# A change to a kernel

A Trainium2 kernel in raw Bass. Each change is traced through the code before it is run; then its result is given, and at the end why.

## The inputs

From the reference program:

~~~python
kernel_name = 'mk_perceiver_d1_seqx_r2_6fbb17'
~~~

The reference program's inputs, by name, type and shape:

~~~text
x: float32 [4, 128, 512]
ctx_1024: float32 [4, 2048, 512]
L0_xattn_w_proj: float32 [512, 512]
L0_xattn_b_proj: float32 [512]
L0_attn_norm_w: float32 [512]
L0_attn_W_in: float32 [512, 192]
L0_attn_b_in: float32 [192]
L0_attn_W_x: float32 [64, 64]
L0_attn_b_x: float32 [64]
L0_attn_W_dt: float32 [64, 64]
L0_attn_b_dt: float32 [64]
L0_attn_W_out: float32 [64, 512]
L0_attn_b_out: float32 [512]
L0_ffn_gate_w: float32 [8, 512]
L0_ffn_gate_bias: float32 [8]
L0_ffn_w1: float32 [8, 512, 512]
L0_ffn_w3: float32 [8, 512, 512]
L0_ffn_w2: float32 [8, 512, 512]
L0_ffn_sw1: float32 [1024, 512]
L0_ffn_sw3: float32 [1024, 512]
L0_ffn_sw2: float32 [512, 1024]
~~~

## The kernel

This version passes the check below. Parts that the changes do not touch are left out, as marked.

~~~python
import concourse.bass as bass
from concourse import mybir
import numpy as np
F32 = mybir.dt.float32
I32 = mybir.dt.int32
F16 = mybir.dt.float16
U32 = mybir.dt.uint32
ALU = mybir.AluOpType
ACT = mybir.ActivationFunctionType
AX = mybir.AxisListType
P = 128
B = 4
D = 512
C = D // P
S = 2048
J = S // P
HD = 32
HG = P // HD
G = B * C
T = B * P
ST = 64
E = 8
K_TOP = 2
HS = J // 2
MB = HG * HG
KS = 3 * HD
KM = KS + 2
SC = float(HD) ** -0.5
EPS = 1e-5
WS = 16.0
NB = K_TOP * T // P + E - 1
NV = NB - E
STAGES = ([("shared", 0, it) for it in range(C)] + [("shared", 1, 0)] + [("block", k, 0) for k in range(NB)]
          + [("shared", 1, it) for it in range(1, C)])
FRONT = C + 1
STAGE_OF = {(kind, a, it): n for n, (kind, a, it) in enumerate(STAGES)}
def stage_of_block(k):
    return STAGE_OF["block", k, 0]
def seq_of_block(k):
    return 1 if k == 0 else k + 2
def seq_of_stage(n):
    kind, a, _ = STAGES[n]
    return seq_of_block(a) if kind == "block" else 2 * a
def home_of(q):
    return {0: 0, 1: 1, 2: 2}.get(q, (q - 1) % 2)
def splits_at(n):
    kind, k, it = STAGES[n]
    if kind == "shared":
        return {1: [(1, 0)], 2: [(1, 1), (2, 0)], 3: [(2, 1), (1, 2), (2, 2)], 4: [(3, 0)]}.get(n, [])
    return ([(seq_of_block(k + 1), m) for m in (1, 2) if k < NB - 1]
            + [(seq_of_block(k + 2), 0) for _ in range(1) if k + 2 < NB])
def build_program(nc, t, out):
    sb = nc.alloc_sbuf_tensor
    scoped = []
    def temp(name, shape, dt):
        h = nc.sbuf_tensor(name, shape, dt)
        scoped.append(h)
        return h.__enter__()
    x = sb("x_tok", [P, B, D], F32)
    xn = sb("xn", [P, B, D], F32)
    big = sb("ao_wproj", [P, 2 * B, D], F32)
    ao = big[:, 0:B, :].rearrange("p b (c n) -> p (b c) n", c=C)
    wproj = big[:, B:2 * B, :]
    yg = big
    xr = wproj.bitcast(F16)
    win = sb("win", [P, C, 4 * ST], F32)
    normw = sb("normw", [P, C], F32)
    biases = sb("biases", [P, 2, D], F32)
    bproj, bout, zero = biases[:, 0, :], biases[:, 1, :], biases[:, 0, :]
    wx = sb("wx", [P, 2 * ST], F32)
    wout = sb("wout", [P, D], F32)
    cols = sb("cols", [P, 4], F32)
    eps = sb("eps", [P, 2], F32)
    gwt = sb("gwt", [P, C, E], F32)
    gbias = sb("gbias", [P, B, E], F32)
# ... lines 76 to 81 left out
    idh = sb("idh", [P, P], F16)
# ... lines 83 to 85 left out
    lnv = sb("lnv", [P, 4, B], F32)
# ... lines 87 to 91 left out
    r1 = sb("r1", [P, 3, B], F32)
# ... lines 93 to 103 left out
    kh = temp("kh", [P, 2, HG, S // 4], F16)
    kl = temp("kl", [P, 2, HG, S // 4], F16)
    kstk = temp("kstk", [KM, 2, HG, HG, S // 4], F16)
    third = wst[0:KM, 1, :, :, :].rearrange("p m c n -> p (m c n)").bitcast(F16)[:, 0:HG * S]
    stacks = [kstk[:, 0, :, :, :], kstk[:, 1, :, :, :],
              third.rearrange("p (q a s) -> p q a s", q=HG, a=HG)]
# ... lines 110 to 113 left out
    q1 = temp("q1", [KS, 2, HG, P], F16)
# ... lines 115 to 149 left out
    xs_rows = nc.dram_tensor("xs_rows", (NB * P, 2 * D), F16, kind="Internal").ap()
    ys_rows = nc.dram_tensor("ys_rows", (NB * P, D), F32, kind="Internal").ap()
    xg, ye = x[:, 0:3, :].bitcast(F16), xn[:, 0:2, :]
    sil = win[:, :, :].rearrange("p (h c) n -> p h (c n)", h=2)
    bank = nc.alloc_psum_tensor("bank", [P, 8, 512], F32)
    def half_bank(n):
        return bank[:, n, :].bitcast(F16)
    sem = nc.alloc_semaphore
    consts = sem("consts_loaded")
    x_in = sem("x_loaded")
# ... lines 160 to 162 left out
    kt_in = [sem("kt_loaded_0"), sem("kt_loaded_1")]
    v_in = [sem("v_loaded_0"), sem("v_loaded_1")]
    k_rep = [[sem(f"k_stacked_{q}_{h}") for h in range(2)] for q in range(3)]
    split_hi = sem("split_hi")
    split_lo = sem("split_lo")
    lo_dve = sem("split_lo_by_vector")
# ... lines 169 to 171 left out
    ln1_var = sem("ln1_var")
    roots = sem("roots")
    xn_done = sem("xn_done")
    xb_done = sem("x_plus_b_proj")
    win_done = sem("win_scaled")
    xs_hi = sem("queries_high")
    xs_lo = sem("queries_low")
    qT_ready = sem("queries_transposed")
    q1_done = sem("queries_copied")
    sh_ready = sem("shifted_transposed")
    q2_done = sem("shifted_copied")
    m_ready = sem("max_ring_filled")
    m_taken = sem("max_ring_taken")
    mx_step = sem("max_step")
    st_done = sem("scores_ready")
# ... lines 187 to 254 left out
    MAXIMA = (range(4, 8), range(8, 12), range(12, MB), range(0, 4))
    def block_of(k):
        h, k = divmod(k, 2 * HG)
        return k // 2, 2 * h + k % 2
    def queries_of(j):
        q = xn[:, :, :].rearrange("p b (c n) -> p (b c) n", c=C)[:, j, :].rearrange("p (a d) -> p a d", a=HG)
        return q, xs[:, j % 2, :, :]
    def maxima_in(i, p):
        j = i + 1 + p // 3
        return [(j, k) for k in MAXIMA[p] if j < G]
    def scores_in(i, p):
        return [n for n in (HS * i + 2 * p + 2, HS * i + 2 * p + 3) if n < HS * G]
    CONSTS = [(wproj[:, :, :], "wproj"), (win[:, :, :], "win"), (normw[:, :], "normw"), (bproj[:, :], "bproj"),
# ... lines 268 to 270 left out
    blk = block.__enter__()
    def stack_rows(eng, j, h, src, rows):
        for row in rows:
            for q in (2 * h, 2 * h + 1):
                eng.dma_start(stacks[j % 3][row:row + HD, q, :, :],
                              src[q * HD:(q + 1) * HD, j % 2, :, :]).then_inc(k_rep[j % 3][h], 16)
    @blk.sync
    def _(sp):
        def load_k(j):
            if j >= 2:
                sp.wait_ge(split_lo, j - 1)
                sp.wait_ge(lo_dve, 2 * min(j // 2, 2))
            sp.dma_start(kt[:, j % 2, :, :], t["keysT"][j]).then_inc(kt_in[j % 2], 16)
        def load_v(j):
            if j >= 2:
                sp.wait_ge(pv_done, HS * (j - 1))
            sp.dma_start(v[:, j % 2, :, :], t["vals"][j]).then_inc(v_in[j % 2], 16)
        def copies(j, h, src, rows):
            stack_rows(sp, j, h, src, rows)
        def stack(j, h):
            sp.wait_ge(split_hi, 2 * j + 2)
            if j >= 3:
                sp.wait_ge(st_done, HS * (j - 3) + HS // 2 * (h + 1))
            copies(j, h, kh, (0, 2 * HD))
            sp.wait_ge(split_lo, j + 1)
            if j == 2:
                sp.wait_ge(lo_dve, 4)
            copies(j, h, kl, (HD,))
        sp.dma_start(x[:, 0, :], t["x"][:, 0, :]).then_inc(x0_in, 16)
        load_k(0)
        sp.dma_start(idh[:, :], t["idh"]).then_inc(id_in, 16)
        sp.dma_start(kstk[KS:KM, :, :, :, :].rearrange("k b q a s -> k (b q a s)"),
                     t["ones"].rearrange("k b a s -> k (b a s)")).then_inc(ones_in, 16)
        sp.dma_start(third[KS:KM, :], t["ones"][:, 0, :, :].rearrange("k a s -> k (a s)")).then_inc(ones_in, 16)
        sp.wait_ge(kt_in[0], 16)
        sp.dma_start(x[:, 1:B, :], t["x"][:, 1:B, :]).then_inc(x_in, 16)
        sp.wait_ge(split_hi, 2)
        copies(0, 0, kh, (0, 2 * HD))
        sp.wait_ge(lo_dve, 2)
        sp.wait_ge(split_lo, 1)
        copies(0, 0, kl, (HD,))
        copies(0, 1, kl, (HD,))
        load_k(1)
        load_v(0)
        stack(1, 0)
        load_k(2)
        stack(1, 1)
        load_k(3)
        load_v(1)
        stack(2, 0)
        stack(2, 1)
        for i in range(G):
            if i + 4 < G:
                load_k(i + 4)
            if 0 < i < G - 1:
                load_v(i + 1)
            if i + 3 < G:
                stack(i + 3, 0)
# ... lines 329 to 332 left out
            if i == G - 2:
                for m in range(3):
                    sp.dma_start(wst[:, 0, m, :, :], t["ffw"][0, m]).then_inc(w_in[0][m], 16)
        sp.wait_ge(st_done, HS * (G - 1))
        for m in range(3):
            sp.dma_start(wst[:, 1, m, :, :], t["ffw"][2, m]).then_inc(w_in[1][m], 16)
        sp.wait_ge(zero_set, 1)
        for k in range(NB):
            sp.dma_start(xs_rows[k * P:(k + 1) * P, :], zero[:, :].bitcast(F16)).then_inc(xs_zero, 16)
        def load_w(q, m, expert):
            sp.wait_ge(w_lo[m], q - 1)
            sp.dma_start(wst[:, q % 2, m, :, :], t["ffw"][expert, m]).then_inc(w_in[q % 2][m], 16)
# ... lines 345 to 354 left out
        def expert_of(k):
            return 2 + k if k < E else over[k - E] + 2
# ... lines 357 to 365 left out
    NC = 16 * len(CONSTS)
    @blk.scalar
    def _(act):
        def split_keys(j, h):
            heads = slice(h * HG // 2, (h + 1) * HG // 2)
            if h == 0:
                act.wait_ge(kt_in[j % 2], 16 * (j // 2 + 1))
                if j >= 2:
                    for half in range(2):
                        act.wait_ge(k_rep[(j - 2) % 3][half], 16 * 6 * ((j - 2) // 3 + 1))
            act.activation(kh[:, j % 2, heads, :].rearrange("p a s -> p (a s)"),
                           kt[:, j % 2, heads, :].rearrange("p a s -> p (a s)"), ACT.Copy).then_inc(split_hi, 1)
        def root(ready, count, b0, b1):
            act.wait_ge(ready, count)
            act.activation(lnv[:, 0, b0:b1], mv[:, b0:b1, 1], ACT.Sqrt, bias=eps[:, 0:1]).then_inc(roots, 1)
        def take_queries(j):
            act.wait_ge(qT_ready, j + 1)
            if j >= 2:
                act.wait_ge(m_ready, MB * (j - 1))
            act.activation(q1[:, j % 2, :, :], half_bank(6 + (j + 1) % 2)[0:KS, 512:1024]
                           .rearrange("k (a t) -> k a t", a=HG), ACT.Copy).then_inc(q1_done, 1)
        def take_shifted(j):
            act.wait_ge(sh_ready, j + 1)
            if j >= 2:
                act.wait_ge(st_done, HS * (j - 1))
            act.activation(q2[:, j % 2, :, :], half_bank(6 + j % 2)[0:KM, 512:1024]
                           .rearrange("k (a t) -> k a t", a=HG), ACT.Copy).then_inc(q2_done, 1)
        def queries_high(j):
            q, z = queries_of(j)
            act.wait_ge(xn_done, j // C + 1)
            if j >= 2:
                act.wait_ge(sh_ready, j - 1)
            act.activation(z[:, :, 0:2 * HD].rearrange("p a (r d) -> p a r d", r=2),
                           q.unsqueeze(2).broadcast_to([P, HG, 2, HD]), ACT.Copy).then_inc(xs_hi, 1)
        def exponent(n):
            act.wait_ge(st_done, n + 1)
            if n >= 4:
                act.wait_ge(pv_done, n - 3)
                act.wait_ge(add_done, n - 3)
            act.activation(pt[:, n % 4, :, :, :].rearrange("p j a t -> p (j a t)"),
                           bank[:, 2 * (n % 2):2 * (n % 2) + 2, :].rearrange("p j n -> p (j n)"),
                           ACT.Exp, scale=SC).then_inc(exp_done, 1)
        act.wait_ge(eps_set, 2)
        act.activation(r1[:, 0, 0:2], eps[:, :], ACT.Sqrt)
        for h in range(2):
            split_keys(0, h)
        root(ln1_var, 1, 0, 1)
        act.wait_ge(split_hi, 2)
        stack_rows(act, 0, 1, kh, (0, 2 * HD))
        queries_high(0)
        queries_high(1)
        take_queries(0)
        take_queries(1)
        root(ln1_var, B, 1, B)
        act.activation(r1[:, 1, 0:2], eps[:, :], ACT.Exp)
        for h in range(2):
            split_keys(1, h)
        take_shifted(0)
        exponent(0)
        exponent(1)
        queries_high(2)
        for i in range(G):
            for p in range(HS // 2):
                for n in scores_in(i, p):
                    exponent(n)
                if p == 1 and i + 2 < G:
                    take_queries(i + 2)
                if i == 0 and p < 2:
                    split_keys(2, p)
                if p in ((2, 3) if i == 0 else (0, 1)) and i + 3 < G:
                    split_keys(i + 3, p % 2)
                if p == 2 and i + 1 < G:
                    take_shifted(i + 1)
                if p == 3 and i + 3 < G:
                    queries_high(i + 3)
        def split_first(m):
            act.wait_ge(w_in[0][m], 16)
            act.activation(ws[:, 0, 0, m, :, :].rearrange("p c n -> p (c n)"),
                           wst[:, 0, m, :, :].rearrange("p c n -> p (c n)"), ACT.Copy, scale=WS).then_inc(w_hi[m], 1)
        def split_high(q, m):
            act.wait_ge(w_in[q % 2][m], 16 * (q // 2 + 1))
            if q >= 3:
                before = C - 1 if q == 3 else stage_of_block(q - 4)
                act.wait_ge((a_ready, b_ready, down_done)[m], before + 1)
            act.activation(ws[:, home_of(q), 0, m, :, :].rearrange("p c n -> p (c n)"),
                           wst[:, q % 2, m, :, :].rearrange("p c n -> p (c n)"), ACT.Copy, scale=WS)\
                .then_inc(w_hi[m], 1)
        def copy_high(b):
            act.wait_ge(h3T_ready, b + 1)
            act.activation(xh[:, :, b * P:(b + 1) * P], bank[:, b, :].rearrange("p (c n) -> p c n", c=C),
                           ACT.Copy).then_inc(xh_done, 1)
        def copy_normed(b):
            act.wait_ge(hnT_ready, b + 1)
            act.activation(hnT[:, :, b * P:(b + 1) * P], bank[:, 4 + b, :].rearrange("p (c n) -> p c n", c=C),
                           ACT.Copy).then_inc(hnT_act, 1)
        for b in range(B):
            root(ln2_var, b + 1, b, b + 1)
            act.activation(lnv[:, 1, b:b + 1], mv[:, b:b + 1, 1], ACT.Sqrt, bias=eps[:, 1:2],
                           scale=1.0 + 1e-8).then_inc(roots, 1)
            if b == 0:
                act.wait_ge(x1_done, 1)
# ... lines 467 to 469 left out
        act.wait_ge(consts, NC)
        act.activation(wo[:, 0, :], wout[:, :], ACT.Copy, scale=WS).then_inc(wo_hi, 1)
        copy_normed(B - 1)
        split_first(1)
# ... lines 474 to 489 left out
        for b in range(B):
            act.activation(xr[:, b, 0:D], xn[:, b, :], ACT.Copy).then_inc(xr_hi, 1)
        act.wait_ge(log_sub, 1)
        act.activation(lgs[:, 1, :, :], lgs[:, 0, :, :], ACT.Exp).then_inc(log_exp, 1)
        def silu(n):
            act.wait_ge(a_ready, n + 1)
            if n >= 2:
                act.wait_ge(mul_done, n - 1)
            act.activation(sil[:, n % 2, :], bank[:, 6 if n == 1 else 4, :], ACT.Silu, scale=1.0 / WS)\
                .then_inc(sil_done, 1)
        def hidden_high(n):
            act.wait_ge(mul_done, n + 1)
            if n >= 2:
                act.wait_ge(down_done, n - 1)
            act.activation(hh[:, n % 2, :], hf[:, n % 2, :], ACT.Copy).then_inc(h_hi, 1)
        def copy_out(k):
            act.wait_ge(down_done, stage_of_block(k) + 1)
            if k >= 2:
                act.wait_ge(y_st[k % 2], 16 * (k // 2))
            act.activation(ye[:, k % 2, :], bank[:, 7, :], ACT.Copy, scale=1.0 / WS).then_inc(ye_done, 1)
        for n, (kind, k, it) in enumerate(STAGES):
            todo = splits_at(n)
# ... lines 512 to 516 left out
                copy_out(STAGES[n - 1][1])
            for q, m in todo[1:]:
                split_high(q, m)
    @blk.gpsimd
    def _(pool):
        def split_keys(j, a):
            if a % 2 == 0 or j in (0, 2):
                pool.wait_ge(split_hi, 2 * j + a // 2 + 1)
            low = pool.tensor_tensor(kl[:, j % 2, a, :], kt[:, j % 2, a, :], kh[:, j % 2, a, :], ALU.subtract)
            if a == HG - 1:
                low.then_inc(split_lo, 1)
        pool.memset(eps[:, 0:1], EPS).then_inc(eps_set, 1)
        pool.memset(eps[:, 1:2], EPS * 1e-8).then_inc(eps_set, 1)
        pool.memset(ones[:, :], 1.0).then_inc(ones_set, 1)
        pool.memset(one[:, :], 1.0).then_inc(one_set, 1)
        pool.memset(trih[:, 1, :], 1.0).then_inc(one_set, 1)
        def queries_low(j):
            q, z = queries_of(j)
            pool.wait_ge(xs_hi, j + 1)
            pool.tensor_tensor(z[:, :, 2 * HD:KS], q, z[:, :, 0:HD], ALU.subtract).then_inc(xs_lo, 1)
        split_keys(0, HG - 1)
        queries_low(0)
        queries_low(1)
        for a in range(HG):
            split_keys(1, a)
        queries_low(2)
        def pair_sum(n):
            pool.wait_ge(exp_done, n + 1)
            if n >= 4:
                pool.wait_ge(den_done, n - 3)
            pool.tensor_tensor(ps2[:, n % 4, :, :], pt[:, n % 4, 0, :, :], pt[:, n % 4, 1, :, :], ALU.add)\
                .then_inc(add_done, 1)
        def add_bias():
            pool.wait_ge(xn_done, B)
            pool.wait_ge(consts, NC)
            for b in range(B):
                pool.tensor_tensor(x[:, b, :], x[:, b, :], bproj[:, :], ALU.add).then_inc(xb_done, 1)
        for i in range(G):
            for hs in range(HS):
                pair_sum(HS * i + hs)
                if i == 0 and hs == 4:
                    split_keys(2, HG - 1)
                if hs in ((5, 7) if i == 0 else (3, 5)) and i + 3 < G:
                    for a in ((0, 1) if hs == (5 if i == 0 else 3) else (2, 3)):
                        split_keys(i + 3, a)
                if hs == HS - 1 and i + 3 < G:
                    queries_low(i + 3)
        add_bias()
        pool.wait_ge(xb_done, B)
        pool.memset(zero[:, :], 0.0).then_inc(zero_set, 1)
        for b in range(B):
            pool.wait_ge(x1_done, b + 1)
# ... lines 569 to 573 left out
        for b in range(B):
            pool.wait_ge(xr_hi, b + 1)
            pool.tensor_tensor(xr[:, b, D:2 * D], xn[:, b, :], xr[:, b, 0:D], ALU.subtract).then_inc(xr_lo, 1)
        def load_x(k):
            if k >= 3:
                pool.wait_ge(xt_ready, k - 2)
            pool.dma_start(xg[:, k % 3, :], xs_rows[k * P:(k + 1) * P, :]).then_inc(xg_in[k % 3], 16)
        def store_y(k):
            pool.wait_ge(ye_done, k + 1)
            pool.dma_start(ys_rows[k * P:(k + 1) * P, :], ye[:, k % 2, :]).then_inc(y_st[k % 2], 16)
# ... lines 584 to 606 left out
    def _(dve):
        links = [0]
        def link(ins):
            links[0] += 1
            ins.then_inc(chain, 1)
            dve.wait_ge(chain, links[0])
        def stats(src, b, done):
            link(dve.bn_stats(st6[:, b, :], src[:, b, :]))
            dve.bn_aggr(mv[:, b, :], st6[:, b, :]).then_inc(done, 1)
        def take_max(j, k):
            a, q = block_of(k)
            dve.wait_ge(m_ready, MB * j + k + 1)
            dve.tensor_reduce(mx[:, a, q:q + 1], bank[:, 4 + k % 2, :], AX.X, ALU.max).then_inc(m_taken, 1)
        def shift(j):
            dve.wait_ge(m_taken, MB * (j + 1))
            z = xs[:, j % 2, :, :]
            dve.tensor_reduce(z[:, :, KS:KS + 1], mx[:, :, :], AX.X, ALU.max, negate=True).then_inc(mx_step, 1)
            dve.tensor_reduce(negm[:, :, 0:1], mx[:, :, :], AX.X, ALU.max, negate=True).then_inc(mx_step, 1)
            dve.wait_ge(mx_step, 4 * j + 1)
            dve.tensor_reduce(negm[:, :, 1:2], z[:, :, KS:KS + 1], AX.X, ALU.max, negate=True).then_inc(mx_step, 1)
            dve.wait_ge(mx_step, 4 * j + 3)
            with nc.allow_low_precision(reason="the sum of two terms is exact and rounded once"):
                dve.tensor_reduce(z[:, :, KS + 1:KM], negm[:, :, :], AX.X, ALU.add).then_inc(mx_step, 1)
        def invert(i):
            dve.wait_ge(den_done, HS * (i + 1))
            if i > 0:
                dve.wait_ge(o_free, i)
            dve.reciprocal(rden[:, :], bank[:, 6 + i % 2, P:2 * P]).then_inc(o_rd, 1)
        def divide(i):
            dve.wait_ge(o_rd, i + 1)
            dve.tensor_tensor(ao[:, i, :], bank[:, 6 + i % 2, 0:P], rden[:, :], ALU.mult).then_inc(o_free, 1)
        def first_norm(b0, b1):
            for b in range(b0, b1):
                stats(x, b, ln1_var)
        def first_normed(b):
            dve.tensor_scalar(xn[:, b, :], x[:, b, :], mv[:, b, 0:1], lnv[:, 2, b:b + 1], ALU.subtract,
                              ALU.mult).then_inc(xn_done, 1)
        dve.wait_ge(x0_in, 16)
        first_norm(0, 1)
        def low_parts(j, h):
            dve.wait_ge(split_hi, 2 * j + h + 1)
            heads = (slice(0, 2), slice(2, 3))[h]
            dve.tensor_tensor(kl[:, j % 2, heads, :], kt[:, j % 2, heads, :], kh[:, j % 2, heads, :], ALU.subtract)\
                .then_inc(lo_dve, 1)
        low_parts(0, 0)
        low_parts(0, 1)
        dve.wait_ge(roots, 1)
        link(dve.reciprocal(lnv[:, 2, 0:1], lnv[:, 0, 0:1]))
        first_normed(0)
        dve.wait_ge(xn_done, 1)
        dve.wait_ge(x_in, 16)
        first_norm(1, B)
        for k in range(0, MB, 2):
            a, q = block_of(k)
            dve.wait_ge(m_ready, k + 2)
            pair = 2 * (k // 2 % 3)
            dve.tensor_reduce(mx[:, a, q:q + 2], bank[:, pair:pair + 2, :], AX.X, ALU.max).then_inc(m_taken, 2)
        shift(0)
        for j, k in maxima_in(-1, 3):
            take_max(j, k)
        dve.wait_ge(roots, 2)
        link(dve.reciprocal(lnv[:, 2, 1:B], lnv[:, 0, 1:B]))
        def scale_win():
            dve.wait_ge(consts, NC)
            for c in range(C):
                dve.tensor_scalar(win[:, c, :], win[:, c, :], normw[:, c:c + 1], None, ALU.mult)\
                    .then_inc(win_done, 1)
        for i in range(G):
            if i == G - 1:
                scale_win()
            for p in range(HS // 2):
                for j, k in maxima_in(i, p):
                    take_max(j, k)
                if p == 0 and i > 0:
                    invert(i - 1)
                    divide(i - 1)
                if p == 1 and i in (1, 5, 9):
                    first_normed(i // C + 1)
                if p == 2 and i + 1 < G:
                    shift(i + 1)
                if p in (1, 2) and i == 0:
                    low_parts(2, p - 1)
        invert(G - 1)
        divide(G - 1)
        def split_low(q, m):
            dve.wait_ge(w_hi[m], q + 1)
            dve.scalar_tensor_tensor(ws[:, home_of(q), 1, m, :, :].rearrange("p c n -> p (c n)"),
                                     wst[:, q % 2, m, :, :].rearrange("p c n -> p (c n)"), WS,
                                     ws[:, home_of(q), 0, m, :, :].rearrange("p c n -> p (c n)"),
                                     ALU.mult, ALU.subtract).then_inc(w_lo[m], 1)
        dve.wait_ge(xb_done, B)
        for b in range(B):
# ... lines 699 to 701 left out
            stats(x1, b, ln2_var)
            dve.wait_ge(roots, 4 + 2 * b)
            link(dve.reciprocal(lnv[:, 2:4, b:b + 1], lnv[:, 0:2, b:b + 1]))
            dve.tensor_scalar(hn[:, b, :], x1[:, b, :], mv[:, b, 0:1], lnv[:, 3, b:b + 1], ALU.subtract, ALU.mult)\
# ... lines 706 to 710 left out
        link(dve.tensor_tensor_scan(upper[:, :], one[:, :], idf[:, :], 0.0, ALU.mult, ALU.add))
        dve.tensor_tensor(trih[:, 0, :], upper[:, :], idf[:, :], ALU.subtract).then_inc(tri_done, 1)
        dve.wait_ge(wo_hi, 1)
        dve.scalar_tensor_tensor(wo[:, 1, :], wout[:, :], WS, wo[:, 0, :], ALU.mult, ALU.subtract).then_inc(wo_lo, 1)
        link(dve.tensor_copy(gwh[:, :, 0:E], gwt[:, :, :]))
        dve.tensor_tensor(gwh[:, :, E:2 * E], gwt[:, :, :], gwh[:, :, 0:E], ALU.subtract).then_inc(gw_split, 1)
        split_low(0, 0)
        split_low(0, 1)
# ... lines 719 to 733 left out
        def third_norm(b):
            dve.wait_ge(roots, 11 + b)
            link(dve.reciprocal(lnv[:, 2, b:b + 1], lnv[:, 0, b:b + 1]))
            dve.tensor_scalar(xn[:, b, :], x2[:, b, :], mv[:, b, 0:1], lnv[:, 2, b:b + 1], ALU.subtract,
                              ALU.mult).then_inc(h3_done, 1)
        def split_tokens(b):
            dve.wait_ge(xh_done, b + 1)
            dve.tensor_tensor(xl[:, :, b * P:(b + 1) * P], bank[:, b, :].rearrange("p (c n) -> p c n", c=C),
                              xh[:, :, b * P:(b + 1) * P], ALU.subtract).then_inc(xl_done, 1)
        for b in range(B):
            dve.wait_ge(scan_out, b + 1)
# ... lines 745 to 758 left out
        def over_e(col):
            return r1[:, col, :].unsqueeze(2).broadcast_to([P, B, E])
        link(dve.tensor_reduce(r1[:, 0, :], lg, AX.X, ALU.max))
        dve.tensor_tensor(lgs[:, 0, :, :], lg, over_e(0), ALU.subtract).then_inc(log_sub, 1)
        def choose_experts():
            dve.wait_ge(log_exp, 1)
# ... lines 765 to 781 left out
            def per_token(row):
                return row.unsqueeze(1).broadcast_to([P, B, E])
# ... lines 784 to 800 left out
        def place_overflow():
            order = iota[:, 0:NV]
            link(dve.tensor_tensor(exb[:, :, :], ex[:, 4, :].unsqueeze(1).broadcast_to([P, NV, E]),
                                   order.unsqueeze(2).broadcast_to([P, NV, E]), ALU.is_le))
            link(dve.tensor_reduce(exo[:, :], exb[:, :, :], AX.X, ALU.add))
            dve.tensor_scalar(exi[:, :], exo[:, :], float(E - 1), None, ALU.min).then_inc(ove_ready, 1)
            for k in range(K_TOP):
                last = dve.tensor_tensor(rk[:, k, :, :], lgs[:, 2, :, :], oneh[:, k, :, :], ALU.mult)
            link(last)
            link(dve.tensor_reduce(gk[:, :, :], rk[:, 0:2, :, :], AX.X, ALU.add))
        def gated(n):
            dve.wait_ge(sil_done, n + 1)
            dve.wait_ge(b_ready, n + 1)
            dve.scalar_tensor_tensor(hf[:, n % 2, :], bank[:, 7 if n == 1 else 5, :], 1.0 / WS, sil[:, n % 2, :],
                                     ALU.mult, ALU.mult).then_inc(mul_done, 1)
        def hidden_low(n):
            dve.wait_ge(h_hi, n + 1)
            dve.tensor_tensor(hl[:, n % 2, :], hf[:, n % 2, :], hh[:, n % 2, :], ALU.subtract).then_inc(h_lo, 1)
        def slots(k):
            dve.wait_ge(xt_ready, k + 1)
            if k >= 2:
                dve.wait_ge(b_ready, stage_of_block(k - 2) + 1)
            dve.tensor_copy(xt[:, k % 2, :, :], half_bank(6).rearrange("p (c n) -> p c n", c=2 * C)).then_inc(xt_done, 1)
        choose_experts()
        def combine(b):
            dve.wait_ge(yg_in[b], 16 * K_TOP)
            link(dve.scalar_tensor_tensor(x2[:, b, :], yg[:, K_TOP * b, :], gk[:, 0, b:b + 1], x2[:, b, :], ALU.mult,
                                          ALU.add))
            link(dve.scalar_tensor_tensor(x2[:, b, :], yg[:, K_TOP * b + 1, :], gk[:, 1, b:b + 1], x2[:, b, :],
                                          ALU.mult, ALU.add))
        def finish(b):
            dve.wait_ge(y_ready, b + 1)
            dve.scalar_tensor_tensor(x1[:, b, :], bank[:, b, :], 1.0 / WS, x2[:, b, :], ALU.mult, ALU.add)\
                .then_inc(x3_done, 1)
# ... lines 835 to 858 left out
        for b in range(1, B):
            combine(b)
            finish(b - 1)
        finish(B - 1)
    @blk.tensor
    def _(pe):
        def queries(j):
            pe.wait_ge(xs_lo, j + 1)
            if j >= 3:
                pe.wait_ge(o_free, j - 2)
            for a in range(HG):
                mm = pe.transpose(half_bank(6 + (j + 1) % 2)[0:KS, 512 + a * P:512 + (a + 1) * P],
                                  xs[:, j % 2, a, 0:KS], idh[:, :])
            mm.then_inc(qT_ready, 1)
        def max_scores(j, k):
            a, q = block_of(k)
            if k == 0:
                pe.wait_ge(q1_done, j + 1)
            if k % (2 * HG) == 0:
                pe.wait_ge(k_rep[j % 3][k // (2 * HG)], 16 * 6 * (j // 3 + 1))
            if j > 0:
                pe.wait_ge(m_taken, MB * j + k - 1)
            elif k >= 6 and k % 2 == 0:
                pe.wait_ge(m_taken, k - 4)
            home = 4 + k % 2 if j > 0 else k % 6
            pe.matmul(bank[:, home, :], q1[:, j % 2, a, :], stacks[j % 3][0:KS, q, a, :],
                      start=True, stop=True).then_inc(m_ready, 1)
        def shifted(j):
            pe.wait_ge(mx_step, 4 * j + 4)
            pe.wait_ge(q1_done, min(j + 2, G))
            for a in range(HG):
                mm = pe.transpose(half_bank(6 + j % 2)[0:KM, 512 + a * P:512 + (a + 1) * P], xs[:, j % 2, a, :],
                                  idh[:, :])
            mm.then_inc(sh_ready, 1)
        def scores(n):
            i, hs = divmod(n, HS)
            if hs == 0:
                pe.wait_ge(q2_done, i + 1)
            if n >= 2:
                pe.wait_ge(exp_done, n - 1)
            for j in range(2):
                tile = 2 * hs + j
                for a in range(HG):
                    mm = pe.matmul(bank[:, 2 * (n % 2) + j, a * P:(a + 1) * P],
                                   stacks[i % 3][:, tile // 4, a, tile % 4 * P:(tile % 4 + 1) * P], q2[:, i % 2, a, :],
                                   start=True, stop=True)
            mm.then_inc(st_done, 1)
# ... lines 906 to 919 left out
        def denominators(n):
            i, hs = divmod(n, HS)
            pe.wait_ge(add_done, n + 1)
            for a in range(HG):
                mm = pe.matmul(bank[a * HD:(a + 1) * HD, 6 + i % 2, P:2 * P], ones[:, :], ps2[:, n % 4, a, :],
                               start=False, stop=(hs == HS - 1), skip_group_check=True)
            mm.then_inc(den_done, 1)
        pe.wait_ge(ones_set, 1)
        pe.wait_ge(id_in, 16)
        queries(0)
        queries(1)
        for k in range(MB):
            max_scores(0, k)
        shifted(0)
        def first_products(i, p):
            tenants = maxima_in(i, p)
            for a, n in enumerate(scores_in(i, p)):
                for j, k in tenants[a:a + 1]:
                    max_scores(j, k)
                if p == 1 and a == 1 and i + 2 < G:
                    queries(i + 2)
                scores(n)
            for j, k in tenants[2:]:
                max_scores(j, k)
        def second_products(i, p):
            done = [HS * i + 2 * p, HS * i + 2 * p + 1]
            for n in (done[0] - 2, done[1] - 2):
                if n >= 0:
                    denominators(n)
            for n in done:
                values(n)
        pe.wait_ge(ones_in, 32)
        scores(0)
        scores(1)
        for j, k in maxima_in(-1, 3):
            max_scores(j, k)
        for i in range(G):
            for p in range(3):
                first_products(i, p)
                second_products(i, p)
            if i + 1 < G:
                shifted(i + 1)
            tenants = maxima_in(i, 3)
            for j, k in tenants[0:2]:
                max_scores(j, k)
            second_products(i, 3)
            for a, n in enumerate(scores_in(i, 3)):
                scores(n)
                for j, k in tenants[2 + a:3 + a]:
                    max_scores(j, k)
        denominators(HS * G - 2)
        denominators(HS * G - 1)
        pe.wait_ge(consts, NC)
        pe.wait_ge(exp_done, HS * G)
        def project(b):
            pe.wait_ge(o_free, C * (b + 1))
            for c in range(C):
                mm = pe.matmul(bank[:, b, :], ao[:, C * b + c, :], wproj[:, c, :], start=(c == 0), stop=(c == C - 1))
            mm.then_inc(proj_done, 1)
        def transpose_normed(b):
            pe.wait_ge(hn_done, b + 1)
            for c in range(C):
                mm = pe.transpose(bank[:, 4 + b, c * P:(c + 1) * P], hn[:, b, c * P:(c + 1) * P], idf[:, :])
            mm.then_inc(hnT_ready, 1)
        def scan_in(b0, b1, n, columns, ready):
            pe.wait_ge(hnT_act, b1)
            part = slice(b0 * P, b1 * P)
            for c in range(C):
                mm = pe.matmul(bank[:, n, part], win[:, c, columns], hnT[:, c, part], start=(c == 0),
                               stop=(c == C - 1))
            mm.then_inc(ready, 1)
        UZ, GG = slice(0, 2 * ST), slice(2 * ST, 4 * ST)
# ... lines 992 to 1007 left out
        pe.wait_ge(uz_done, 1)
        pe.matmul(bank[:, 2, :], wx[ST:2 * ST, :], uz[ST:2 * ST, :], start=True, stop=True).then_inc(dt_ready, 1)
        pe.matmul(bank[:, 3, :], wx[0:ST, :], uz[0:ST, :], start=True, stop=True).then_inc(ut_ready, 1)
        scan_in(2, B, 1, GG, g_ready)
        pe.wait_ge(wo_lo, 1)
        for b in range(B):
# ... lines 1014 to 1016 left out
            mm.then_inc(scan_out, 1)
        def up(n, it, tokens=slice(0, T), last=True, parts=range(2)):
            part = slice(it * P, (it + 1) * P)
            home = home_of(seq_of_stage(n))
# ... lines 1021 to 1044 left out
        def transpose_slots(k):
            pe.wait_ge(xg_in[k % 3], 16 * (k // 3 + 1))
            pe.wait_ge(xt_done, k) if k else pe.wait_ge(mul_done, 2)
            for c in range(2 * C):
                mm = pe.transpose(half_bank(6)[:, c * P:(c + 1) * P], xg[:, k % 3, c * P:(c + 1) * P], idh[:, :])
            mm.then_inc(xt_ready, 1)
        def transpose_tokens(b):
            pe.wait_ge(h3_done, b + 1)
            for c in range(C):
                mm = pe.transpose(bank[:, b, c * P:(c + 1) * P], xn[:, b, c * P:(c + 1) * P], idf[:, :])
            mm.then_inc(h3T_ready, 1)
        FIRST, SECOND = slice(0, T // 2), slice(T // 2, T)
# ... lines 1057 to 1089 left out
        def down(n):
# ... lines 1091 to 1094 left out
            if kind == "shared":
# ... lines 1096 to 1107 left out
                return
            pe.wait_ge(ye_done, k) if k else pe.wait_ge(mul_done, 2)
            for it in range(C):
                part = slice(it * P, (it + 1) * P)
# ... lines 1112 to 1119 left out
        for n, (kind, k, it) in enumerate(STAGES):
            if n < 2:
                continue
            pe.wait_ge(mul_done, n if n > 2 else 1)
            if kind == "shared":
                up(n, it)
# ... lines 1126 to 1139 left out
def kernel(**inputs):
# ... lines 1141 to 1144 left out
    def rows(w):
        w = w.reshape(*w.shape[:-2], w.shape[-2] // P, P, w.shape[-1])
        return np.moveaxis(w, -2, -3)
    def spread(row):
        return np.broadcast_to(row, (P, *row.shape))
# ... lines 1150 to 1181 left out
    for name, arr in arrays.items():
        arr = np.ascontiguousarray(arr)
        feed[f"in_{name}"] = arr
        aps[name] = nc.dram_tensor(f"in_{name}", arr.shape, mybir.dt.from_np(arr.dtype), kind="ExternalInput").ap()
    out = nc.dram_tensor("out_0", (B, P, D), F32, kind="ExternalOutput").ap()
# ... lines 1187 to 1190 left out
~~~

## The check

Each version is built for the chip and then run in the instruction-level simulator with its race detector on. The run must end, and the outputs must be finite and agree with the reference within bounds. A version can fail by a data race, a semaphore race, a deadlock, NaN or inf, wrong values, a read of memory that it has not written, or a refusal by the build. The simulator fills memory that was never written with NaN and refuses most reads of bytes that still belong to an earlier tile. The race detector takes semaphore waits and drains, with what follows from them, as order. Queue order serves between TensorE's matmuls and transposes, except in the row-tile case below; on another engine it does not order a compute instruction's write after an earlier compute instruction's read, whatever the distance. It also counts as data races, when nothing orders them, two engines on one PSUM bank and 32-partition quadrant, reads included; two matmuls from different row tiles of one tiling mode into one bank and quadrant; and two Pool instructions in which different Q7 cores both read or both write the same 16 partitions, the cores being counted from each operand's start partition. A wait on an engine's compute instruction covers its earlier compute instructions. Most reads of SBUF or PSUM bytes last written under another tensor's name are refused, padding included.

## Change 1, to the kernel above

~~~diff
--- before.py
+++ after.py
@@ -30,6 +30,7 @@
 WS = 16.0
 NB = K_TOP * T // P + E - 1
 NV = NB - E
+ROWS = 3
 STAGES = ([("shared", 0, it) for it in range(C)] + [("shared", 1, 0)] + [("block", k, 0) for k in range(NB)]
           + [("shared", 1, it) for it in range(1, C)])
 FRONT = C + 1
@@ -63,6 +64,8 @@
     wproj = big[:, B:2 * B, :]
     yg = big
     xr = wproj.bitcast(F16)
+    wide = wproj.bitcast(F16).rearrange("p n (a z c) -> p n a z c", a=HG, z=2)
+    zw, q0 = wide[:, 0:2, :, :, :], wide[:, 2:4, :, :, :]
     win = sb("win", [P, C, 4 * ST], F32)
     normw = sb("normw", [P, C], F32)
     biases = sb("biases", [P, 2, D], F32)
@@ -176,6 +179,11 @@
     win_done = sem("win_scaled")
     xs_hi = sem("queries_high")
     xs_lo = sem("queries_low")
+    wide_hi = sem("wide_queries_high")
+    wide_lo = sem("wide_queries_low")
+    wide_lo0 = sem("wide_queries_low_by_vector")
+    wq_ready = sem("wide_queries_transposed")
+    wq_done = sem("wide_queries_copied")
     qT_ready = sem("queries_transposed")
     q1_done = sem("queries_copied")
     sh_ready = sem("shifted_transposed")
@@ -278,8 +286,9 @@
     def _(sp):
         def load_k(j):
             if j >= 2:
-                sp.wait_ge(split_lo, j - 1)
-                sp.wait_ge(lo_dve, 2 * min(j // 2, 2))
+                sp.wait_ge(lo_dve, 2 if j < 4 else 4)
+                if j > 2:
+                    sp.wait_ge(split_lo, j - 2)
             sp.dma_start(kt[:, j % 2, :, :], t["keysT"][j]).then_inc(kt_in[j % 2], 16)
         def load_v(j):
             if j >= 2:
@@ -292,31 +301,27 @@
             if j >= 3:
                 sp.wait_ge(st_done, HS * (j - 3) + HS // 2 * (h + 1))
             copies(j, h, kh, (0, 2 * HD))
-            sp.wait_ge(split_lo, j + 1)
-            if j == 2:
-                sp.wait_ge(lo_dve, 4)
+            if j > 0:
+                sp.wait_ge(split_lo, j)
+            if j in (0, 2):
+                sp.wait_ge(lo_dve, 2 if j == 0 else 4)
             copies(j, h, kl, (HD,))
         sp.dma_start(x[:, 0, :], t["x"][:, 0, :]).then_inc(x0_in, 16)
         load_k(0)
         sp.dma_start(idh[:, :], t["idh"]).then_inc(id_in, 16)
+        load_k(1)
+        stack(0, 0)
+        load_k(2)
+        load_v(0)
         sp.dma_start(kstk[KS:KM, :, :, :, :].rearrange("k b q a s -> k (b q a s)"),
                      t["ones"].rearrange("k b a s -> k (b a s)")).then_inc(ones_in, 16)
         sp.dma_start(third[KS:KM, :], t["ones"][:, 0, :, :].rearrange("k a s -> k (a s)")).then_inc(ones_in, 16)
-        sp.wait_ge(kt_in[0], 16)
-        sp.dma_start(x[:, 1:B, :], t["x"][:, 1:B, :]).then_inc(x_in, 16)
-        sp.wait_ge(split_hi, 2)
-        copies(0, 0, kh, (0, 2 * HD))
-        sp.wait_ge(lo_dve, 2)
-        sp.wait_ge(split_lo, 1)
-        copies(0, 0, kl, (HD,))
-        copies(0, 1, kl, (HD,))
-        load_k(1)
-        load_v(0)
+        stack(0, 1)
         stack(1, 0)
-        load_k(2)
         stack(1, 1)
         load_k(3)
         load_v(1)
+        sp.dma_start(x[:, 1:B, :], t["x"][:, 1:B, :]).then_inc(x_in, 16)
         stack(2, 0)
         stack(2, 1)
         for i in range(G):
@@ -373,13 +378,32 @@
                 if j >= 2:
                     for half in range(2):
                         act.wait_ge(k_rep[(j - 2) % 3][half], 16 * 6 * ((j - 2) // 3 + 1))
+                    if j - 2 < ROWS:
+                        act.wait_ge(m_ready, MB * (j - 1))
             act.activation(kh[:, j % 2, heads, :].rearrange("p a s -> p (a s)"),
                            kt[:, j % 2, heads, :].rearrange("p a s -> p (a s)"), ACT.Copy).then_inc(split_hi, 1)
         def root(ready, count, b0, b1):
             act.wait_ge(ready, count)
             act.activation(lnv[:, 0, b0:b1], mv[:, b0:b1, 1], ACT.Sqrt, bias=eps[:, 0:1]).then_inc(roots, 1)
+        def wide_high(j):
+            q, _ = queries_of(j)
+            act.wait_ge(xn_done, 1)
+            if j >= 2:
+                act.wait_ge(wq_ready, j - 1)
+            act.activation(zw[:, j % 2, :, 0, :].rearrange("p a (r d) -> p a r d", r=HG),
+                           q.unsqueeze(2).broadcast_to([P, HG, HG, HD]), ACT.Copy).then_inc(wide_hi, 1)
+        def take_wide(j):
+            if j >= 2:
+                act.wait_ge(m_ready, MB * (j - 1))
+            act.wait_ge(wq_ready, j + 1)
+            for half in range(2):
+                act.activation(q0[:, j % 2, 2 * half:2 * half + 2, :, :].rearrange("k a z t -> k (a z t)"),
+                               half_bank(6 + (j + 1) % 2)[:, 512 * half:512 * half + 512], ACT.Copy).then_inc(wq_done, 1)
         def take_queries(j):
-            act.wait_ge(qT_ready, j + 1)
+            if j < ROWS:
+                take_wide(j)
+                return
+            act.wait_ge(qT_ready, j - ROWS + 1)
             if j >= 2:
                 act.wait_ge(m_ready, MB * (j - 1))
             act.activation(q1[:, j % 2, :, :], half_bank(6 + (j + 1) % 2)[0:KS, 512:1024]
@@ -407,19 +431,19 @@
                            ACT.Exp, scale=SC).then_inc(exp_done, 1)
         act.wait_ge(eps_set, 2)
         act.activation(r1[:, 0, 0:2], eps[:, :], ACT.Sqrt)
+        root(ln1_var, 1, 0, 1)
+        wide_high(0)
         for h in range(2):
             split_keys(0, h)
-        root(ln1_var, 1, 0, 1)
-        act.wait_ge(split_hi, 2)
-        stack_rows(act, 0, 1, kh, (0, 2 * HD))
+        take_queries(0)
+        wide_high(1)
         queries_high(0)
-        queries_high(1)
-        take_queries(0)
-        take_queries(1)
-        root(ln1_var, B, 1, B)
-        act.activation(r1[:, 1, 0:2], eps[:, :], ACT.Exp)
         for h in range(2):
             split_keys(1, h)
+        queries_high(1)
+        take_queries(1)
+        wide_high(2)
+        act.activation(r1[:, 1, 0:2], eps[:, :], ACT.Exp)
         take_shifted(0)
         exponent(0)
         exponent(1)
@@ -432,11 +456,15 @@
                     take_queries(i + 2)
                 if i == 0 and p < 2:
                     split_keys(2, p)
-                if p in ((2, 3) if i == 0 else (0, 1)) and i + 3 < G:
+                if p in ((2, 3) if i + 1 < ROWS else (0, 1)) and i + 3 < G:
                     split_keys(i + 3, p % 2)
                 if p == 2 and i + 1 < G:
                     take_shifted(i + 1)
-                if p == 3 and i + 3 < G:
+                if i == 1 and p == 2:
+                    root(ln1_var, B, 1, B)
+                if i == 2 and p == 0:
+                    queries_high(C)
+                if p == 3 and i + 3 < G and i != 1:
                     queries_high(i + 3)
         def split_first(m):
             act.wait_ge(w_in[0][m], 16)
@@ -520,7 +548,7 @@
     @blk.gpsimd
     def _(pool):
         def split_keys(j, a):
-            if a % 2 == 0 or j in (0, 2):
+            if a % 2 == 0 or j == 2:
                 pool.wait_ge(split_hi, 2 * j + a // 2 + 1)
             low = pool.tensor_tensor(kl[:, j % 2, a, :], kt[:, j % 2, a, :], kh[:, j % 2, a, :], ALU.subtract)
             if a == HG - 1:
@@ -534,11 +562,19 @@
             q, z = queries_of(j)
             pool.wait_ge(xs_hi, j + 1)
             pool.tensor_tensor(z[:, :, 2 * HD:KS], q, z[:, :, 0:HD], ALU.subtract).then_inc(xs_lo, 1)
-        split_keys(0, HG - 1)
+        def wide_low(j):
+            q, _ = queries_of(j)
+            pool.wait_ge(wide_hi, j + 1)
+            wide = zw[:, j % 2, :, 1, :].rearrange("p a (r d) -> p a r d", r=HG)
+            pool.tensor_tensor(wide, q.unsqueeze(2).broadcast_to([P, HG, HG, HD]),
+                               zw[:, j % 2, :, 0, :].rearrange("p a (r d) -> p a r d", r=HG), ALU.subtract)\
+                .then_inc(wide_lo, 1)
+        wide_low(1)
         queries_low(0)
-        queries_low(1)
         for a in range(HG):
             split_keys(1, a)
+        queries_low(1)
+        wide_low(2)
         queries_low(2)
         def pair_sum(n):
             pool.wait_ge(exp_done, n + 1)
@@ -556,10 +592,13 @@
                 pair_sum(HS * i + hs)
                 if i == 0 and hs == 4:
                     split_keys(2, HG - 1)
-                if hs in ((5, 7) if i == 0 else (3, 5)) and i + 3 < G:
-                    for a in ((0, 1) if hs == (5 if i == 0 else 3) else (2, 3)):
+                late = 2 * (i + 1 < ROWS)
+                if hs in (3 + late, 5 + late) and i + 3 < G:
+                    for a in ((0, 1) if hs == 3 + late else (2, 3)):
                         split_keys(i + 3, a)
-                if hs == HS - 1 and i + 3 < G:
+                if i == 2 and hs == 1:
+                    queries_low(C)
+                if hs == HS - 1 and i + 3 < G and i != 1:
                     queries_low(i + 3)
         add_bias()
         pool.wait_ge(xb_done, B)
@@ -645,17 +684,19 @@
         first_norm(0, 1)
         def low_parts(j, h):
             dve.wait_ge(split_hi, 2 * j + h + 1)
-            heads = (slice(0, 2), slice(2, 3))[h]
+            heads = slice(2 * h, 2 * h + 2) if j == 0 else (slice(0, 2), slice(2, 3))[h]
             dve.tensor_tensor(kl[:, j % 2, heads, :], kt[:, j % 2, heads, :], kh[:, j % 2, heads, :], ALU.subtract)\
                 .then_inc(lo_dve, 1)
-        low_parts(0, 0)
-        low_parts(0, 1)
         dve.wait_ge(roots, 1)
         link(dve.reciprocal(lnv[:, 2, 0:1], lnv[:, 0, 0:1]))
         first_normed(0)
         dve.wait_ge(xn_done, 1)
-        dve.wait_ge(x_in, 16)
-        first_norm(1, B)
+        dve.wait_ge(wide_hi, 1)
+        dve.tensor_tensor(zw[:, 0, :, 1, :].rearrange("p a (r d) -> p a r d", r=HG),
+                          queries_of(0)[0].unsqueeze(2).broadcast_to([P, HG, HG, HD]),
+                          zw[:, 0, :, 0, :].rearrange("p a (r d) -> p a r d", r=HG), ALU.subtract).then_inc(wide_lo0, 1)
+        low_parts(0, 0)
+        low_parts(0, 1)
         for k in range(0, MB, 2):
             a, q = block_of(k)
             dve.wait_ge(m_ready, k + 2)
@@ -664,8 +705,6 @@
         shift(0)
         for j, k in maxima_in(-1, 3):
             take_max(j, k)
-        dve.wait_ge(roots, 2)
-        link(dve.reciprocal(lnv[:, 2, 1:B], lnv[:, 0, 1:B]))
         def scale_win():
             dve.wait_ge(consts, NC)
             for c in range(C):
@@ -680,7 +719,14 @@
                 if p == 0 and i > 0:
                     invert(i - 1)
                     divide(i - 1)
-                if p == 1 and i in (1, 5, 9):
+                if i == 1 and p < 3:
+                    dve.wait_ge(x_in, 16)
+                    first_norm(p + 1, p + 2)
+                if i == 1 and p == 3:
+                    dve.wait_ge(roots, 2)
+                    link(dve.reciprocal(lnv[:, 2, 1:B], lnv[:, 0, 1:B]))
+                    first_normed(1)
+                if p == 1 and i in (5, 9):
                     first_normed(i // C + 1)
                 if p == 2 and i + 1 < G:
                     shift(i + 1)
@@ -862,7 +908,16 @@
         finish(B - 1)
     @blk.tensor
     def _(pe):
+        def wide_queries(j):
+            pe.wait_ge(wide_lo, j) if j else pe.wait_ge(wide_lo0, 1)
+            for n in range(2 * HG):
+                mm = pe.transpose(half_bank(6 + (j + 1) % 2)[:, n * P:(n + 1) * P], zw[:, j % 2, n // 2, n % 2, :],
+                                  idh[:, :])
+            mm.then_inc(wq_ready, 1)
         def queries(j):
+            if j < ROWS:
+                wide_queries(j)
+                return
             pe.wait_ge(xs_lo, j + 1)
             if j >= 3:
                 pe.wait_ge(o_free, j - 2)
@@ -873,19 +928,41 @@
         def max_scores(j, k):
             a, q = block_of(k)
             if k == 0:
-                pe.wait_ge(q1_done, j + 1)
+                pe.wait_ge(q1_done, j - ROWS + 1)
             if k % (2 * HG) == 0:
                 pe.wait_ge(k_rep[j % 3][k // (2 * HG)], 16 * 6 * (j // 3 + 1))
+            pe.wait_ge(m_taken, MB * j + k - 1)
+            pe.matmul(bank[:, 4 + k % 2, :], q1[:, j % 2, a, :], stacks[j % 3][0:KS, q, a, :],
+                      start=True, stop=True).then_inc(m_ready, 1)
+        def max_pair(j, k):
+            a, q = block_of(k)
+            pe.wait_ge(wq_done, 2 * j + a // 2 + 1)
+            pe.wait_ge(split_hi, 2 * j + a // 2 + 1)
             if j > 0:
-                pe.wait_ge(m_taken, MB * j + k - 1)
-            elif k >= 6 and k % 2 == 0:
+                pe.wait_ge(m_taken, MB * j + k)
+            elif k >= 6:
                 pe.wait_ge(m_taken, k - 4)
-            home = 4 + k % 2 if j > 0 else k % 6
-            pe.matmul(bank[:, home, :], q1[:, j % 2, a, :], stacks[j % 3][0:KS, q, a, :],
-                      start=True, stop=True).then_inc(m_ready, 1)
+            home = 4 if j > 0 else k % 6
+            for n, (z, keys) in enumerate(((0, kh), (1, kh), (0, kl))):
+                if n == 2 and j > 0:
+                    pe.wait_ge(split_lo, j)
+                if n == 2 and j in (0, 2):
+                    pe.wait_ge(lo_dve, j + (a // 2 + 1 if j == 0 else 2))
+                for d in range(2):
+                    lanes = slice((q + d) * HD, (q + d + 1) * HD)
+                    mm = pe.matmul(bank[:, home + d, :], q0[lanes, j % 2, a, z, :], keys[lanes, j % 2, a, :],
+                                   start=(n == 0), stop=(n == 2))
+                    if n == 2:
+                        mm.then_inc(m_ready, 1)
         def shifted(j):
             pe.wait_ge(mx_step, 4 * j + 4)
-            pe.wait_ge(q1_done, min(j + 2, G))
+            if j < ROWS:
+                pe.wait_ge(xs_lo, j + 1)
+            following = min(j + 1, G - 1)
+            if following < ROWS:
+                pe.wait_ge(wq_done, 2 * following + 2)
+            else:
+                pe.wait_ge(q1_done, following - ROWS + 1)
             for a in range(HG):
                 mm = pe.transpose(half_bank(6 + j % 2)[0:KM, 512 + a * P:512 + (a + 1) * P], xs[:, j % 2, a, :],
                                   idh[:, :])
@@ -894,6 +971,8 @@
             i, hs = divmod(n, HS)
             if hs == 0:
                 pe.wait_ge(q2_done, i + 1)
+            if i < ROWS and hs % (HS // 2) == 0:
+                pe.wait_ge(k_rep[i % 3][hs // (HS // 2)], 16 * 6 * (i // 3 + 1))
             if n >= 2:
                 pe.wait_ge(exp_done, n - 1)
             for j in range(2):
@@ -927,12 +1006,21 @@
         pe.wait_ge(ones_set, 1)
         pe.wait_ge(id_in, 16)
         queries(0)
-        queries(1)
-        for k in range(MB):
-            max_scores(0, k)
+        for k in range(0, MB, 2):
+            if k == 8:
+                queries(1)
+            max_pair(0, k)
         shifted(0)
         def first_products(i, p):
             tenants = maxima_in(i, p)
+            if tenants and tenants[0][0] < ROWS:
+                max_pair(*tenants[0])
+                for n in scores_in(i, p):
+                    scores(n)
+                if p == 1:
+                    queries(i + 2)
+                max_pair(*tenants[2])
+                return
             for a, n in enumerate(scores_in(i, p)):
                 for j, k in tenants[a:a + 1]:
                     max_scores(j, k)
@@ -951,8 +1039,8 @@
         pe.wait_ge(ones_in, 32)
         scores(0)
         scores(1)
-        for j, k in maxima_in(-1, 3):
-            max_scores(j, k)
+        for j, k in maxima_in(-1, 3)[0::2]:
+            max_pair(j, k)
         for i in range(G):
             for p in range(3):
                 first_products(i, p)
@@ -960,6 +1048,13 @@
             if i + 1 < G:
                 shifted(i + 1)
             tenants = maxima_in(i, 3)
+            if tenants and tenants[0][0] < ROWS:
+                max_pair(*tenants[0])
+                second_products(i, 3)
+                for n in scores_in(i, 3):
+                    scores(n)
+                max_pair(*tenants[2])
+                continue
             for j, k in tenants[0:2]:
                 max_scores(j, k)
             second_products(i, 3)
~~~

### Trace

1. Hunks in diff order.
 - `ROWS = 3`. Views `zw`, `q0` on the `wproj` half of `ao_wproj`. Semaphores `wide_hi`, `wide_lo`, `wide_lo0`, `wq_ready`, `wq_done`.
 - SP: new counts in `load_k` and `stack`; start order changed; the `x[:, 1:B]` load moved after `load_v(1)`.
 - ACT: `m_ready` wait in `split_keys`; `wide_high`, `take_wide`; `qT_ready` renumbered; start order; `root(ln1_var, B, 1, B)` and `queries_high(C)` moved into the loop.
 - Pool: no split for j=0; `wide_low`; `late`; `queries_low(C)` moved.
 - DVE: head slices, wide low part for j=0, norms of b=1..3 moved to i=1.
 - PE: `wide_queries`, `max_pair`, renumbered `q1_done`, waits in `shifted` and `scores`, loops.

2. Shapes. `wproj` is [128, 4, 512] F32, so 4 x 1024 F16 = 4 x (4·2·128). `zw` takes n=0,1 and `q0` n=2,3, so they are disjoint, and `ao` is the other half of `big`. Eight 128-column transposes fill 1024 F16, exactly one 2 KiB bank. `take_wide` copies 512 twice: half 0 is a=0,1, half 1 is a=2,3. `pe.wait_ge(wq_done, 2 * j + a // 2 + 1)` matches. No new SBUF is allocated.

3. Values. `zw` repeats each head's 32 entries four times, so after transposition partition 32r+d holds entry d. `kh[lanes, ...]` holds key quarter q+d, just what `stack_rows` copies from. The three products are high·high, low·high, high·low, as the stack of 96 rows gave. The output is [128, 512] F32, one bank, in accumulation order n=0..2 with start only at n=0.

4. Do row tiles share a bank? d=0 and d=1 use 32-row tiles q and q+1, into `home` and `home+1`. All three matmuls of one d are in one tile. For j=0: k=0,2,4 take banks 0-1, 2-3, 4-5. k=6 returns to 0-1 after `m_taken` 2; k=8 changes to tiles 64 and 96 in banks 2-3 after `m_taken` 4, when pair k=2 is read. k=14 uses 2-3 after 10. For j=1,2 banks 4-5 wait for `MB * j + k`, everything earlier. `max_scores(3, 0)` waits 47 and k=1 waits 48, so each bank was read.

5. Can `m_ready` be met out of order? d=0 and d=1 increment it from different row tiles, and `take_max` of even k waits only for the first. The Trainium skill's TensorE page states that matmuls start and end in program order, also across packed tiles, so the first increment belongs to d=0. If the detector drops this order across row tiles the wait is doubtful; that remains the smaller risk.

6. Banks 6 and 7. `wide_queries(0)` writes 7, (1) writes 6, (2) writes 7. Does the full-bank write hit an accumulator? Group 0 accumulates in bank 6, starting after `shifted(0)`; (2) is issued at i=0, p=1 into bank 7, whose group 1 begins later. `shifted(0)` in bank 6 waits `wq_done` 4, `shifted(1)` in bank 7 waits 6, `shifted(2)` waits `q1_done` 1. Bank 7's reader of j=0 finished before, since `max_pair(0, ·)` with a=2 waited `wq_done` 2. `queries(3)` in bank 6 waits `o_free` 1.
 Denominators use `start=False`; each later `shifted` transpose clears the bank's bits again, so the wide columns leave no residue. `values` is partly left out.

7. Key counts. Pool now completes `split_lo` = j for j>=1; DVE gives `lo_dve` 2 for j=0 and 4 for j=2. `load_k(2)` waits `lo_dve` 2, `load_k(3)` adds `split_lo` 1, `load_k(4)` waits 4 and `split_lo` 2: each covers the old reader of that `kt` slot. `max_pair` at n=2 waits `lo_dve` 1 or 2 for j=0, `split_lo` 1 for j=1, `split_lo` 2 and `lo_dve` 4 for j=2. Overwriting `kh`/`kl` for j=2,3,4 waits `m_ready` 16, 32, 48 plus the `k_rep` copies; Pool and DVE follow through `split_hi`.

8. Does the removed stack wait matter? `max_pair` reads `kh` directly, so `scores` needs its own; the added `k_rep[i % 3][...]` wait at hs=0 and hs=4 serves i<3. For i>=3, `max_scores` still waits.

9. Start-up deadlock? ACT: root, `wide_high(0)`, splits, `take_queries(0)`. DVE forms the low part after `wide_hi` 1 and gives `wide_lo0`; PE transposes. ACT then gives `wide_hi` 2; Pool `wide_low(1)` gives `wide_lo` 1, which PE needs at k=8. `wide_high(2)` waits `wq_ready` 1. `shifted(0)` needs `xs_lo` 1, `wq_done` 4, `mx_step` 4; all are ahead in program order.

10. i=0: ACT `split_keys(3, 0)` at p=2 waits `m_ready` 32. PE reaches it in `first_products(0, 2)`, needing `exp_done` 6 for `scores(7)`, already issued. Pool blocks after `pair_sum(5)`; PE needs `add_done` 6 until `second_products(0, 3)`, which suffices, and exponents 8, 9 need `add_done` 5 and 6. `max_pair(2, 0)` finds `lo_dve` 4 after DVE's p=2. No cycle. At i=1 the pattern repeats with 48.

11. Norms. At i=1 DVE raises `ln1_var` to 4 over p=0..2; ACT's root runs at p=2 and gives `roots` 2; DVE at p=3 writes `xn` b=1, `xn_done` 2. `queries_high(4)` at i=2, p=0 waits 2 and `sh_ready` 3; Pool's low part follows pair sum 17; `queries(4)` at p=1 gets `xs_lo` 5. The `xs_hi` order stays 0,1,2,3,4,5. `x` arrives before by `x_in`.

12. Who writes `wproj` otherwise? `CONSTS` loads it. The issuing lines lie in the omitted part of SP's loop, probably near lines 329 to 332. After `stack(4, ·)`, `split_hi` 10 implies ACT's wait of `m_ready` 48, hence all reads of `zw` and `q0` are finished. An issue at i=0 would not be covered; the lines are unseen.

13. Operands. Start partitions 0/32/64/96 are allowed row tiles; fp16 operands lie in SBUF; Pool touches no PSUM. Broadcast reads have three free dimensions with one output of the same shape.

14. Weighing: no printed line breaks an order or a value. The riskiest new access is `q0` in `wproj` against the constants' load, closed for loads from i=1 by `act.wait_ge(m_ready, MB * (j - 1))` with j=4 through `split_hi`. The forecast is a pass, with a data race there as the main alternative.

Verdict before the run: it passes the check (chance of passing: 72 in 100).

### Result

The version passed the check. It also gave the right result on a Trainium2 chip.

## Why change 1 passed

A near version failed with a data race:

~~~text
PsumBankConflict: PSUM bank conflict (core 0): Activation READ(bank) and the earlier PE WRITE(bank) both use PSUM bank 7, partitions 0-31, and nothing orders them: the earlier instruction is PE instruction #8 and engine Activation is only synchronized with PE instructions through #4.
Prior Instruction I-3713 :  PE Matmult out=[dt.float16@bank_set+8064:[[8192, 128], [1, 128]]] in=[dt.float16@idh_set:[[128, 128], [1, 128]], dt.float16@ao_wproj_set+4992:[[8192, 128], [1, 128]]] start_tensor_calc=True stop_tensor_calc=True is_transpose=True tile_size=(128, 128) tile_position=(0, 0)  update:S[wide_queries_transposed]++1
[cut]
~~~

From that version to this one:

~~~diff
--- before.py
+++ after.py
@@ -390,5 +390,5 @@
             act.wait_ge(xn_done, 1)
             if j >= 2:
-                act.wait_ge(wq_ready, 2 * (j - 1))
+                act.wait_ge(wq_ready, j - 1)
             act.activation(zw[:, j % 2, :, 0, :].rearrange("p a (r d) -> p a r d", r=HG),
                            q.unsqueeze(2).broadcast_to([P, HG, HG, HD]), ACT.Copy).then_inc(wide_hi, 1)
@@ -396,6 +396,6 @@
             if j >= 2:
                 act.wait_ge(m_ready, MB * (j - 1))
+            act.wait_ge(wq_ready, j + 1)
             for half in range(2):
-                act.wait_ge(wq_ready, 2 * j + half + 1)
                 act.activation(q0[:, j % 2, 2 * half:2 * half + 2, :, :].rearrange("k a z t -> k (a z t)"),
                                half_bank(6 + (j + 1) % 2)[:, 512 * half:512 * half + 512], ACT.Copy).then_inc(wq_done, 1)
@@ -457,5 +457,5 @@
                 if i == 0 and p < 2:
                     split_keys(2, p)
-                if p in ((2, 3) if i == 0 else (0, 1)) and i + 3 < G:
+                if p in ((2, 3) if i + 1 < ROWS else (0, 1)) and i + 3 < G:
                     split_keys(i + 3, p % 2)
                 if p == 2 and i + 1 < G:
@@ -593,6 +593,7 @@
                 if i == 0 and hs == 4:
                     split_keys(2, HG - 1)
-                if hs in ((5, 7) if i == 0 else (3, 5)) and i + 3 < G:
-                    for a in ((0, 1) if hs == (5 if i == 0 else 3) else (2, 3)):
+                late = 2 * (i + 1 < ROWS)
+                if hs in (3 + late, 5 + late) and i + 3 < G:
+                    for a in ((0, 1) if hs == 3 + late else (2, 3)):
                         split_keys(i + 3, a)
                 if i == 2 and hs == 1:
@@ -913,6 +914,5 @@
                 mm = pe.transpose(half_bank(6 + (j + 1) % 2)[:, n * P:(n + 1) * P], zw[:, j % 2, n // 2, n % 2, :],
                                   idh[:, :])
-                if n % HG == HG - 1:
-                    mm.then_inc(wq_ready, 1)
+            mm.then_inc(wq_ready, 1)
         def queries(j):
             if j < ROWS:
~~~

The riskiest place is bank 7. `wide_queries(0)` fills it with eight transposes and `take_wide(0)` reads it in two 512-column halves. The halves hold different columns but share one bank and its quadrants. By the check's text and the Trainium skill's PSUM page, two engines may not use one bank and quadrant unordered, even on disjoint columns.

The passing version increments once, after the loop (`mm.then_inc(wq_ready, 1)`). It waits `act.wait_ge(wq_ready, j + 1)` before either copy, so all eight writes precede both reads.

The near version incremented after n=3 and n=7 and waited `2 * j + half + 1`. Its first copy therefore started at 1, after four transposes. The message fits exactly. The out offset 8064 is 7168 + 7·128, so n=7 in bank 7. The input offset 4992 is 4096 + 896, so j%2=0 and a=3, z=1. "PE instruction #8" is this transpose, and "through #4" is the first increment. The reader is likely the half-0 copy of j=0, as the Activation instruction is cut off.

`wide_high` keeps its meaning: `j - 1` now stands for what `2 * (j - 1)` counted, all transposes of request j-2. The later overwrites of the bank stay behind `wq_done`, for example 6 before `shifted(1)`, which writes bank 7.

The trace in hindsight. No step of the argument was found false. Step 1's summary slips: `queries_high(C)` was already in the loop, at i=1, and moved to i=2, as step 11 has it. The pass rests on many closed counts, notably steps 6, 7 and 10. The decisive one is missing: step 2 noted that eight transposes fill "exactly one 2 KiB bank" and matched `wq_done`. No step tested the `wq_ready` wait of the half-0 copy against the transposes of the second half, the fault that the message reports. The other lines of that diff delay the key splits at i=1; the message does not concern them.

The result settles step 5's doubt for this checker: the two `m_ready` increments from different row tiles were accepted. Step 12 rested on left-out lines and guessed where the `CONSTS` load is issued; the pass shows no race there. Step 6 left `values` open, and that too gave no failure. The chip's correct result is a separate observation.

To carry over. When a whole PSUM bank is filled by several TensorE instructions and read in parts by another engine, check that the first part's wait covers the last write into that bank and quadrant that is not itself held behind that read, not just the columns read.
